# A change to a kernel

A Trainium2 kernel in Tile for eight cores. Each change is traced through the code before it is run; then its result is given, and at the end why.

## The inputs

From the reference program:

~~~python
kernel_name = 'mk_conv_preact_d2_conv_nhwc256_f8c1e7'
~~~

The reference program's inputs, by name, type and shape, before any split over the cores:

~~~text
x: bfloat16 [1, 128, 256, 256]
L0_conv_ln_w: bfloat16 [128, 256, 256]
L0_conv_ln_b: bfloat16 [128, 256, 256]
L0_conv_wq: bfloat16 [256, 128]
L0_conv_wk: bfloat16 [256, 128]
L0_conv_wv: bfloat16 [256, 128]
L0_conv_wb: bfloat16 [4, 128]
L0_conv_wg_w: bfloat16 [256, 128]
L0_conv_wg_b: bfloat16 [256]
L0_conv_wrep_w: bfloat16 [128, 256]
L0_conv_wrep_b: bfloat16 [128]
L1_conv_nonbatched_bias: bfloat16 [1, 8, 256, 256]
L1_conv_Wq: bfloat16 [256, 256]
L1_conv_Wk: bfloat16 [256, 256]
L1_conv_Wv: bfloat16 [256, 256]
L1_conv_Wg: bfloat16 [256, 256]
L1_conv_gating_bias: bfloat16 [256]
L1_conv_Wo: bfloat16 [256, 256]
L1_conv_bo: bfloat16 [256]
~~~

## The kernel

This version passes the check below. Lines that stand in the diff are not repeated here, as marked.

~~~python
import concourse.bass as bass
import concourse.tile as tile
from concourse import mybir
from concourse.libnrt import ArmIdentity
from concourse.masks import make_identity
from concourse.kernels.custom_comms.mesh import (
    tile_mesh_allgather_device,
    tile_mesh_alltoall_device,
)
from concourse.kernels.custom_comms.operand import get_peer_info
dt = mybir.dt
ACT = mybir.ActivationFunctionType
ALU = mybir.AluOpType
AX = mybir.AxisListType
BF, FH, F32, FR = dt.bfloat16, dt.float16, dt.float32, dt.float32r
GROUPS = [list(range(8))]
CORE3 = ("core_a", "core_b", "hbm")
ROWS = 32
CH = 16
def input_shard_spec():
    return {
        "x": (None, None, CORE3, None),
        "L0_conv_ln_w": (None, CORE3, None),
        "L0_conv_ln_b": (None, CORE3, None),
    }
def kernel(tc, ins, outs):
# ... lines 27 to 33 stand in the diff
        ones_b = cp.tile([128, 128], BF, name="ones_b")
        ones_n = cp.tile([128, 128], BF, name="ones_n")
        POOL.memset(ones_n[:], 2.0**-18)
        DVE.memset(ones_b[:], 1.0)
        make_identity(nc, id_b[:])
        make_identity(nc, id_h[:])
        shift = cp.tile([128, 1], F32, name="shift")
        DVE.memset(shift[:], -20.0)
        shift1 = cp.tile([128, 1], F32, name="shift1")
        DVE.memset(shift1[:], 20.0)
        w1 = {n: cp.tile([128, 2, 256], BF, name="w1_" + n) for n in ("q", "k", "v", "g", "o")}
        nbT = cp.tile([128, 8, 2, 256], BF, name="nbT")
        gb1 = cp.tile([128, 2], F32, name="gb1")
        bo1 = cp.tile([128, 2], F32, name="bo1")
# ... lines 48 to 53 stand in the diff
            tc.psum_pool(name="ps0", bufs=1) as ps,
        ):
            def bank(shape, dtype=F32, name="m"):
                return ps.tile(shape, dtype, name=name, tag="m", bufs=4)
            def pair_bank(shape, name="S"):
                return ps.tile(shape, F32, name=name, tag="S", bufs=2)
            x = lp.tile([128, ROWS, 256], BF, name="x")
# ... lines 61 to 69 stand in the diff
            wvT = lp.tile([128, 4, 65], FR, name="wvT")
            wrT = lp.tile([128, 2, 128], BF, name="wrT")
            raw = {}
            for n in ("wv", "wg_w", "wq", "wk"):
                raw[n] = lp.tile([128, 2, 128], BF, name="raw_" + n)
# ... lines 75 to 93 stand in the diff
                xc = x[:, 2 * t : 2 * t + 2].rearrange("p r j -> p (r j)")
                if t % 2:
                    SC.activation(sq[:], xc, ACT.Square)
                else:
                    DVE.tensor_tensor(sq[:], xc, xc, ALU.mult)
                PE.matmul(acc[0][:], ones_n[:], xc, start=t == 0, stop=t == 15)
                PE.matmul(acc[1][:], ones_n[:], sq[:], start=t == 0, stop=t == 15)
            st = lp.tile([128, 64], F32, name="st")
            for a in range(2):
                DVE.tensor_reduce(
                    st[:, 32 * a : 32 * a + 32],
                    acc[a][:].rearrange("p (r g e) -> p g r e", r=2, e=8),
                    AX.XY,
                    ALU.add,
# ... lines 108 to 113 stand in the diff
                for t in range(2):
                    PE.transpose(pt[:, t * 128 : t * 128 + 128], raw[n][:, t], id_b[:])
                if n == "wv":
                    DVE.tensor_copy(wvT[:, :, :64], pt[:].rearrange("p (h c) -> p h c", h=4))
                else:
                    DVE.tensor_scalar(dst[:], pt[:], sc, None, ALU.mult)
            pt = bank([128, 4], BF)
            PE.transpose(pt[:], raw["wb"][:], id_b[:4, :4])
            DVE.tensor_copy(wvT[:, :, 64], pt[:])
            pt = bank([128, 2, 128], BF)
            wrp = lp.tile([128, 4, 64], BF, name="wrp")
            DVE.tensor_copy(wrp[:], raw["wr"][:].rearrange("o (c h) -> o h c", h=4))
            for t in range(2):
                PE.transpose(pt[:, t], wrp[:, 2 * t : 2 * t + 2].rearrange("o h c -> o (h c)"), id_b[:])
            DVE.tensor_copy(wrT[:], pt[:])
            tot = lp.tile([128, 64], F32, name="tot")
            DVE.tensor_reduce(tot[:], stall[:].rearrange("p r f -> p f r"), AX.X, ALU.add)
            mean, ex2 = tot[:, :32], tot[:, 32:]
            var = lp.tile([128, 32], F32, name="var")
            u = lp.tile([128, 32], F32, name="u")
            ratio = lp.tile([128, 32], F32, name="ratio")
            lnv = lp.tile([128, 1], F32, name="lnv")
            ma = lp.tile([128, 32], F32, name="ma")
            DVE.tensor_tensor(var[:], mean, mean, ALU.mult)
            DVE.tensor_tensor(var[:], ex2, var[:], ALU.subtract)
            DVE.tensor_scalar(u[:], var[:], 1e-5, None, ALU.add)
            DVE.reciprocal(ratio[:], u[:])
            DVE.tensor_tensor(ratio[:], ratio[:], var[:], ALU.mult)
# ... lines 142 to 187 stand in the diff
                tc, ball[:], bloc[:].rearrange("p t h r -> p (t h r)"), "R p f -> S p R f", replica_groups=GROUPS
            )
            POOL.memset(vx[:, :, :, :, 64:65], 2.0)
            for n, key in (("q", "Wq"), ("k", "Wk"), ("v", "Wv"), ("g", "Wg"), ("o", "Wo")):
                rw = wp.tile([128, 2, 256], BF, name="rw")
                nc.sync.dma_start(rw[:], ins["L1_conv_" + key][:, :].rearrange("(t p) c -> p t c", p=128))
                pt = bank([128, 2, 2, 128], BF)
# ... lines 195 to 203 stand in the diff
                    for t in range(2):
                        PE.transpose(
                            pt[:, kt, 128 * t : 128 * t + 128], rn[:, t, 128 * kt : 128 * kt + 128], id_b[:]
                        )
# ... lines 208 to 234 stand in the diff
                pg = bank([128, 512], name="pg")
                PE.matmul(
                    pg[:], wgT[:, 128 * g : 128 * g + 128], xl[:, 512 * rr : 512 * rr + 512], start=True, stop=True
                )
                SC.activation(gts[rr][:, g], pg[:], ACT.Tanh, bias=gb0h[:, g : g + 1], scale=0.5)
            def project(rr, part):
                if part == 0:
                    qs[rr] = qk[:, 0, rr % 2]
                    ks[rr] = qk[:, 1, rr % 2]
                g = part // 2
                w, dst = ((wqT, qs[rr]), (wkT, ks[rr]))[part % 2]
                pq = bank([128, 512], name="pq")
                PE.matmul(
                    pq[:], w[:, 128 * g : 128 * g + 128], xl[:, 512 * rr : 512 * rr + 512], start=True, stop=True
                )
                if part % 2:
                    SC.copy(dst[:, g], pq[:])
                else:
                    DVE.tensor_copy(dst[:, g], pq[:])
            def scores(u):
# ... lines 255 to 261 stand in the diff
                        PE.matmul(
# ... lines 263 to 274 stand in the diff
                if g == 0:
                    os_[r] = wp.tile([128, 2, 4, 64], FH, name="o")
                O = bank([128, 2, 2, 65], name="O")
                for qt in range(2):
                    for b in range(2):
                        for kt in range(2):
                            PE.matmul(
                                O[:, qt, b],
                                P[:, b, kt, 128 * qt : 128 * qt + 128],
                                vx[:, r, kt, 2 * g + b],
                                start=kt == 0,
                                stop=kt == 1,
                            )
                rec = recs[:, u].rearrange("p (t b) -> p t b", t=2)
                DVE.reciprocal(rec, O[:, :, :, 64])
                DVE.tensor_tensor(
                    os_[r][:, :, 2 * g : 2 * g + 2],
                    O[:, :, :, :64],
                    rec.unsqueeze(3).to_broadcast([128, 2, 2, 64]),
                    ALU.mult,
                )
            def turn(r):
                o = os_.pop(r)
                oT = bank([128, 2, 256], FH, name="oT")
                for g in range(2):
                    for qt in range(2):
                        PE.transpose(
                            oT[:, g, 128 * qt : 128 * qt + 128],
                            o[:, qt, 2 * g : 2 * g + 2].rearrange("p h c -> p (h c)"),
                            id_h[:],
                        )
                ogs[r] = wp.tile([128, 2, 256], FH, name="og")
                DVE.scalar_tensor_tensor(
                    ogs[r][:], gts[r // 2][:, :, 256 * (r % 2) : 256 * (r % 2) + 256], 1.0, oT[:], ALU.add, ALU.mult
                )
            def finish_row(r):
                og = ogs.pop(r)
                y = bank([128, 2, 128], name="y")
                for jt in range(2):
                    js = slice(128 * jt, 128 * jt + 128)
                    PE.matmul(y[:, jt], og[:, 0, js], wrT[:, 0], start=True, stop=False)
# ... lines 316 to 329 stand in the diff
            for rr in range(4):
                for g in range(2):
                    gate(rr, g)
            for u in range(N0 + 4):
                if u + 1 < N0:
                    scores(u + 1)
                if u // 4 + 1 < ROWS // 2:
                    project(u // 4 + 1, u % 4)
                if u % 2 == 1 and u // 4 + 4 < ROWS // 2:
                    gate(u // 4 + 4, u % 4 // 2)
                if 0 <= u - 1 < N0:
                    average(u - 1)
                if u % 2 == 1 and 0 <= u // 2 - 1 < ROWS:
# ... lines 343 to 348 stand in the diff
            tc.psum_pool(name="ps1", bufs=1) as ps,
# ... lines 350 to 362 stand in the diff
                DVE.bn_aggr(mv[:, jt], bn2[:, jt].rearrange("p q s -> p (q s)"))
            DVE.tensor_tensor(tmp[:], mv[:, :, 0], mv[:, :, 0], ALU.mult)
            DVE.tensor_tensor(mv[:, :, 1], mv[:, :, 1], tmp[:], ALU.add)
            mva = lp.tile([128, 8, 4], F32, name="mva")
# ... lines 367 to 379 stand in the diff
            PE.matmul(pst[:].rearrange("p a b -> p (a b)"), blk[:], ms[:], start=True, stop=True)
            gs = lp.tile([128, 2, 2], F32, name="gs")
            DVE.tensor_copy(gs[:], pst[:])
            rj = lp.tile([128, 2], F32, name="rj")
            DVE.tensor_tensor(rj[:], gs[:, :, 0], gs[:, :, 0], ALU.mult)
# ... lines 385 to 449 stand in the diff
                    return n // 4, (n // 2) % 2, n % 2
                def project(c2, part):
                    if part == 0:
                        qs[c2] = wp.tile([128, 2, 2, 256], FH, name="qT1", bufs=3)
                        ks[c2] = wp.tile([128, 2, 2, 256], FH, name="kT1", bufs=3)
                        gs_[c2] = wp.tile([128, 2, 2, 256], FH, name="gT1", bufs=3)
                    if part < 6:
                        n, dst = (("q", qs[c2]), ("k", ks[c2]), ("g", gs_[c2]))[part // 2]
                        e = part % 2
                        pq = bank([128, 512], name="pq")
                        for jt in range(2):
                            PE.matmul(
                                pq[:],
                                w1[n][:, jt, 128 * e : 128 * e + 128],
                                xn[:, jt, 2 * c2 : 2 * c2 + 2].rearrange("p c i -> p (c i)"),
                                start=jt == 0,
                                stop=jt == 1,
                            )
                        d = dst[:, e].rearrange("p c i -> p (c i)")
                        if n == "q":
                            SC.activation(d, pq[:], ACT.Copy, scale=32.0**-0.5)
                        elif n == "k":
                            SC.copy(d, pq[:])
                        else:
# ... lines 474 to 479 stand in the diff
                                PE.matmul(
                                    pv[:, it],
                                    xn[:, jt, c, 128 * it : 128 * it + 128],
                                    w1["v"][:, jt],
                                    start=jt == 0,
                                    stop=jt == 1,
                                )
                        SC.copy(V[:, c, :, :, :32], pv[:].rearrange("p t (h d) -> p t h d", h=8))
                def scores(n1, n2):
                    two = n2 is not None and 0 <= n2 < N1
                    one = n1 is not None and n1 < N1
                    S1, S2 = [None] * 2, [None] * 2
                    if two:
                        c, g, hp = where(n2)
                        for b in range(2):
                            S2[b] = ps.tile([128, 2, 256], F32, name="S2", tag="S2", bufs=3)
                            if b == 0:
                                PE.matmul(S2[b][:], id_b[:], nbT[:, 4 * g + 2 * hp + b], start=True, stop=False)
                        Ms = Mss[n2 // 2]
                        for b in range(2):
                            pp = slice(32 * (2 * hp + b), 32 * (2 * hp + b) + 32)
                            PE.matmul(
                                S2[b][:],
                                ones_b[pp, :],
                                Ms[pp].unsqueeze(1).to_broadcast([32, 2, 256]),
                                start=b == 1,
                                stop=False,
                                tile_position=(32 * (2 * hp + b), 0),
                            )
                    if one:
                        for b in range(2):
                            S1[b] = ps.tile([128, 2, 256], F32, name="S1", tag="S1", bufs=2)
                    for t in range(2):
                        if one:
                            c, g, hp = where(n1)
                            for b in range(2):
                                pp = slice(32 * (2 * hp + b), 32 * (2 * hp + b) + 32)
                                PE.matmul(
                                    S1[b][:, t],
                                    qs[c // 2][pp, g, c % 2, 128 * t : 128 * t + 128],
                                    ks[c // 2][pp, g, c % 2],
                                    start=True,
                                    stop=True,
                                    tile_position=(32 * (2 * hp + b), 0),
                                )
                        if two:
                            c, g, hp = where(n2)
                            for b in range(2):
                                pp = slice(32 * (2 * hp + b), 32 * (2 * hp + b) + 32)
                                PE.matmul(
                                    S2[b][:, t],
                                    ks[c // 2][pp, g, c % 2, 128 * t : 128 * t + 128],
                                    qs[c // 2][pp, g, c % 2],
                                    start=False,
                                    stop=t == 1,
                                    tile_position=(32 * (2 * hp + b), 0),
                                )
                    if two:
                        P = Ps[n2] = wp.tile([128, 2, 2, 256], BF, name="P1", bufs=5)
                        SC.activation(P[:, 1], S2[1][:], ACT.Exp, bias=shift1[:])
                        POOL.tensor_tensor(P[:, 1], P[:, 1], nbT[:, 4 * g + 2 * hp + 1], ALU.mult)
                        SC.activation(P[:, 0], S2[0][:], ACT.Exp)
                    if one:
                        c, g, hp = where(n1)
                        m = Mp[(n1 // 2) % 4]
                        for b in range(2):
                            DVE.tensor_reduce(m[:, :, 2 * hp + b, 0], S1[b][:], AX.X, ALU.max, negate=True)
                def turn_max(G):
                    MT = bank([128, 256], BF, name="MT")
                    m = Mp[G % 4]
                    for qt in range(2):
                        PE.transpose(
                            MT[:, 128 * qt : 128 * qt + 128], m[:, qt].rearrange("p h e -> p (h e)"), id_b[:]
                        )
                    Mss[G] = wp.tile([128, 256], BF, name="Ms")
                    SC.copy(Mss[G][:], MT[:])
                def average(n):
                    c, g, hp = where(n)
                    P = Ps.pop(n)
                    if g == 0 and hp == 0:
                        os_[c] = wp.tile([128, 2, 256], FH, name="o1")
                    if hp == 0:
                        Os[n // 2] = bank([128, 2, 4, 33], name="O")
                    O = Os[n // 2]
                    for qt in range(2):
                        for b in range(2):
                            for kt in range(2):
                                PE.matmul(
                                    O[:, qt, 2 * hp + b],
                                    P[:, b, kt, 128 * qt : 128 * qt + 128],
                                    V[:, c, kt, 4 * g + 2 * hp + b],
                                    start=kt == 0,
                                    stop=kt == 1,
                                )
                    if hp == 1:
                        rec = wp.tile([128, 2, 4], F32, name="rec1")
                        DVE.reciprocal(rec[:], O[:, :, :, 32])
                        DVE.tensor_tensor(
                            os_[c][:, :, 128 * g : 128 * g + 128].rearrange("p t (h d) -> p t h d", h=4),
                            O[:, :, :, :32],
                            rec[:].unsqueeze(3).to_broadcast([128, 2, 4, 32]),
                            ALU.mult,
                        )
                def turn(c):
                    o = os_.pop(c)
                    oT = bank([128, 2, 256], FH, name="oT")
                    for g in range(2):
                        for qt in range(2):
                            PE.transpose(
                                oT[:, g, 128 * qt : 128 * qt + 128], o[:, qt, 128 * g : 128 * g + 128], id_h[:]
                            )
                    ogs[c] = wp.tile([128, 2, 256], FH, name="og1")
# ... lines 592 to 600 stand in the diff
                        PE.matmul(y[:, it], og[:, 0, isl], w1["o"][:, 0], start=True, stop=False)
                        PE.matmul(y[:, it], og[:, 1, isl], w1["o"][:, 1], start=False, stop=False)
                        for jt in range(2):
                            PE.matmul(
                                y[:, it, 128 * jt : 128 * jt + 128],
                                Xr[:, jt, c, isl],
                                id_h[:],
# ... lines 608 to 616 stand in the diff
                    scores(n + 4, n + 1)
                    if n % 2 == 0 and 0 <= n // 2 + 1 < 2 * CH:
                        turn_max(n // 2 + 1)
                    k = n + 4
                    if k // 8 + 1 < CH // 2:
                        project(k // 8 + 1, k % 8)
                    if 0 <= n - 1 < N1:
                        average(n - 1)
                    if n >= 4:
                        c = n // 4 - 1
                        if n % 4 == 1:
# ... lines 628 to 631 stand in the diff
~~~

## The check

Each version is built for the chip and then run in the instruction-level simulator with its race detector on. The run must end, and the outputs must be finite and agree with the reference within bounds. A version can fail by a data race, a semaphore race, a deadlock, NaN or inf, wrong values, a read of memory that it has not written, or a refusal by the build. The simulator fills memory that was never written with NaN and refuses most reads of bytes that still belong to an earlier tile. Tile gives a tile its slot at its first write; tiles of one tag take their slots in the order in which the code first writes them, while other ready work may be reordered; a deadlock over slots is found when the kernel is built.

## Change 1, to the kernel above

~~~diff
--- before.py
+++ after.py
@@ -27,7 +27,7 @@
     nc = tc.nc
     out = outs[0]
     PE, DVE, SC, POOL = nc.tensor, nc.vector, nc.scalar, nc.gpsimd
-    stage = nc.dram_tensor("gather_stage", [8, 8, 128, 1024], BF)
+    stage = nc.dram_tensor("gather_stage", [8, CH, 256, 256], BF)
     with tc.sbuf_pool(name="const", bufs=1) as cp:
         id_b = cp.tile([128, 128], BF, name="id_b")
         id_h = cp.tile([128, 128], FH, name="id_h")
@@ -48,6 +48,18 @@
         bn2 = cp.tile([128, 2, 8, 6], F32, name="bn2")
         recs = cp.tile([128, 2 * ROWS, 4], F32, name="recs")
         lw = cp.tile([128, ROWS, 256], BF, name="lw", tag="A")
+        X = cp.tile([128, 2, 8, 2, CH, 16], FH, name="X")
+        blk = cp.tile([128, 128], F32, name="blk")
+        blk3 = blk[:].rearrange("p (g e) -> p g e", e=8)
+        POOL.memset(blk[:], 1.0 / 64.0)
+        POOL.affine_select(out=blk3, in_=blk3, compare_op=ALU.is_ge, fill=0.0, base=0,
+                           pattern=[[-8, 16], [0, 8]], channel_multiplier=1)
+        POOL.affine_select(out=blk3, in_=blk3, compare_op=ALU.is_ge, fill=0.0, base=7,
+                           pattern=[[8, 16], [0, 8]], channel_multiplier=-1)
+        Mp = [cp.tile([128, 2, 4, 32], BF, name=f"Mp{a}") for a in range(4)]
+        for m in Mp:
+            POOL.memset(m[:], 0.0)
+        dummy = cp.tile([128, 2], F32, name="dummy")
         with (
             tc.sbuf_pool(name="l0", bufs=1) as lp,
             tc.sbuf_pool(name="l0w", bufs=2) as wp,
@@ -61,9 +73,9 @@
             lb = lp.tile([128, ROWS, 256], BF, name="lb", tag="B")
             for t in range(8):
                 nc.sync.dma_start(x[:, 4 * t : 4 * t + 4], ins["x"][0, :, 4 * t : 4 * t + 4])
-            warm = bank([128, 128], name="warm")
+            warm = bank([128, 512], name="warm")
             for t in range(30):
-                PE.matmul(warm[:], ones_b[:], ones_b[:], start=True, stop=True)
+                PE.matmul(warm[:, :128], ones_b[:], ones_b[:], start=True, stop=True)
             wqT = lp.tile([128, 256], FR, name="wqT")
             wkT = lp.tile([128, 256], FR, name="wkT")
             wgT = lp.tile([128, 256], FR, name="wgT")
@@ -75,19 +87,11 @@
                 nc.sync.dma_start(raw[n][:], ins["L0_conv_" + n][:, :].rearrange("(t p) c -> p t c", p=128))
             raw["wb"] = lp.tile([4, 128], BF, name="raw_wb")
             nc.sync.dma_start(raw["wb"][:], ins["L0_conv_wb"][:, :])
-            for t in range(2):
-                rs = slice(16 * t, 16 * t + 16)
-                nc.sync.dma_start(lw[:, rs], ins["L0_conv_ln_w"][:, rs])
-            for t in range(2):
-                rs = slice(16 * t, 16 * t + 16)
-                nc.sync.dma_start(lb[:, rs], ins["L0_conv_ln_b"][:, rs])
+            nc.sync.dma_start(lw[:, :16], ins["L0_conv_ln_w"][:, :16])
             raw["wr"] = lp.tile([128, 256], BF, name="raw_wr")
-            nc.sync.dma_start(raw["wr"][:], ins["L0_conv_wrep_w"][:, :])
             gb0 = lp.tile([128, 2], BF, name="gb0")
-            nc.sync.dma_start(gb0[:], ins["L0_conv_wg_b"][:].rearrange("(t p) -> p t", p=128))
             gb0h = lp.tile([128, 2], F32, name="gb0h")
             rb0 = lp.tile([128, 128], BF, name="rb0")
-            nc.sync.dma_start(rb0[:], ins["L0_conv_wrep_b"][:].partition_broadcast(128))
             acc = [bank([128, 512], name=f"acc{a}") for a in range(2)]
             for t in range(16):
                 sq = wp.tile([128, 512], BF, name="sq", bufs=3)
@@ -108,6 +112,14 @@
                 )
             stall = lp.tile([128, 8, 64], F32, name="stall", tag="ga")
             tile_mesh_allgather_device(tc, stall[:], st[:], "R p f -> S p R f", replica_groups=GROUPS)
+            DVE.tensor_copy(lw[:, 16:24, :8], stall[:, :, :8])
+            nc.sync.dma_start(lw[:, 16:], ins["L0_conv_ln_w"][:, 16:])
+            for t in range(2):
+                rs = slice(16 * t, 16 * t + 16)
+                nc.sync.dma_start(lb[:, rs], ins["L0_conv_ln_b"][:, rs])
+            nc.sync.dma_start(raw["wr"][:], ins["L0_conv_wrep_w"][:, :])
+            nc.sync.dma_start(gb0[:], ins["L0_conv_wg_b"][:].rearrange("(t p) -> p t", p=128))
+            nc.sync.dma_start(rb0[:], ins["L0_conv_wrep_b"][:].partition_broadcast(128))
             DVE.tensor_scalar(gb0h[:], gb0[:], 0.5, None, ALU.mult)
             for n, dst, sc in (("wv", None, 1.0), ("wg_w", wgT, 1.0), ("wq", wqT, 0.125), ("wk", wkT, 1.0)):
                 pt = bank([128, 256], BF)
@@ -142,46 +154,64 @@
             DVE.tensor_reduce(lnv[:], ratio[:], AX.X, ALU.add)
             DVE.tensor_scalar(lnv[:], lnv[:], 1.0 / 32.0, 1e-5, ALU.mult, ALU.add)
             SC.activation(u[:], u[:], ACT.Sqrt, scale=lnv[:])
+            SC.activation(dummy[:], u[:, :2], ACT.Exp, scale=0.0)
             DVE.reciprocal(u[:], u[:])
             DVE.scalar_tensor_tensor(ma[:], mean, -1.0, u[:], ALU.mult, ALU.mult)
             xl = lp.tile([128, ROWS * 256], FR, name="xl")
             xl3 = xl[:].rearrange("p (r j) -> p r j", j=256)
             vx = lp.tile([128, ROWS, 2, 4, 65], FH, name="vx")
             bloc = lp.tile([128, 2, 4, ROWS], FH, name="bloc")
+            def normalise(g):
+                js = slice(8 * g, 8 * g + 8)
+                if g % 3 == 1:
+                    t1 = wp.tile([128, ROWS, 8], F32, name="t1p", bufs=3)
+                    SC.activation(t1[:], x[:, :, js], ACT.Identity, bias=ma[:, g : g + 1], scale=u[:, g : g + 1])
+                    POOL.tensor_tensor(t1[:], t1[:], lw[:, :, js], ALU.mult)
+                    POOL.tensor_tensor(xl3[:, :, js], t1[:], lb[:, :, js], ALU.add)
+                else:
+                    t1 = wp.tile([128, ROWS, 8], F32, name="t1", bufs=3)
+                    DVE.scalar_tensor_tensor(
+                        t1[:], x[:, :, js], mean[:, g : g + 1], lw[:, :, js], ALU.subtract, ALU.mult
+                    )
+                    DVE.scalar_tensor_tensor(
+                        xl3[:, :, js], t1[:], u[:, g : g + 1], lb[:, :, js], ALU.mult, ALU.add
+                    )
+                wb = bank([128, 256], name="warm1")
+                PE.matmul(wb[:], wqT[:, :128], xl3[:, :, js], start=True, stop=True)
+            def values(jt, r):
+                single = r % 4 == 2
+                if single:
+                    pvs = [bank([128, 260], name="pv1") for q in range(2)]
+                else:
+                    pv = pair_bank([128, 2, 512], name="pv")
+                    pvs = [pv[:, q, :260] for q in range(2)]
+                for q in range(2):
+                    k0 = 256 * (r + q) + 128 * jt
+                    PE.matmul(
+                        pvs[q][:] if single else pvs[q],
+                        xl[:, k0 : k0 + 128],
+                        wvT[:].rearrange("p h c -> p (h c)"),
+                        start=True,
+                        stop=True,
+                    )
+                if single:
+                    for q in range(2):
+                        dst = vx[:, r + q, jt].rearrange("p h c -> p (h c)")
+                        if jt == 1:
+                            DVE.tensor_copy(dst, pvs[q][:])
+                        else:
+                            SC.copy(dst, pvs[q][:])
+                else:
+                    SC.copy(vx[:, r : r + 2, jt].rearrange("p q h c -> p q (h c)"), pv[:, :, :260])
+            for g in range(16):
+                normalise(g)
+            for r in range(0, ROWS, 2):
+                values(0, r)
+            for g in range(16, 32):
+                normalise(g)
+            for r in range(0, ROWS, 2):
+                values(1, r)
             for jt in range(2):
-                for g in range(16 * jt, 16 * jt + 16):
-                    js = slice(8 * g, 8 * g + 8)
-                    if g % 3 == 1:
-                        t1 = wp.tile([128, ROWS, 8], F32, name="t1p", bufs=3)
-                        SC.activation(
-                            t1[:], x[:, :, js], ACT.Identity, bias=ma[:, g : g + 1], scale=u[:, g : g + 1]
-                        )
-                        POOL.tensor_tensor(t1[:], t1[:], lw[:, :, js], ALU.mult)
-                        POOL.tensor_tensor(xl3[:, :, js], t1[:], lb[:, :, js], ALU.add)
-                    else:
-                        t1 = wp.tile([128, ROWS, 8], F32, name="t1", bufs=3)
-                        DVE.scalar_tensor_tensor(
-                            t1[:], x[:, :, js], mean[:, g : g + 1], lw[:, :, js], ALU.subtract, ALU.mult
-                        )
-                        DVE.scalar_tensor_tensor(
-                            xl3[:, :, js], t1[:], u[:, g : g + 1], lb[:, :, js], ALU.mult, ALU.add
-                        )
-                for r in range(0, ROWS, 2):
-                    pv = pair_bank([128, 2, 512], name="pv")
-                    for q in range(2):
-                        k0 = 256 * (r + q) + 128 * jt
-                        PE.matmul(
-                            pv[:, q, :260],
-                            xl[:, k0 : k0 + 128],
-                            wvT[:].rearrange("p h c -> p (h c)"),
-                            start=True,
-                            stop=True,
-                        )
-                    dst = vx[:, r : r + 2, jt].rearrange("p q h c -> p q (h c)")
-                    if jt == 1 and r % 4 == 2:
-                        DVE.tensor_copy(dst, pv[:, :, :260])
-                    else:
-                        SC.copy(dst, pv[:, :, :260])
                 DVE.tensor_copy(bloc[:, jt], vx[:, :, jt, :, 64].rearrange("p r h -> p h r"))
             ball = lp.tile([128, 8, 256], FH, name="ball", tag="ga")
             tile_mesh_allgather_device(
@@ -195,9 +225,9 @@
                 for jt in range(2):
                     for t in range(2):
                         PE.transpose(pt[:, jt, t], rw[:, t, 128 * jt : 128 * jt + 128], id_b[:])
-                DVE.tensor_copy(w1[n][:], pt[:].rearrange("p j t e -> p j (t e)"))
+                SC.copy(w1[n][:], pt[:].rearrange("p j t e -> p j (t e)"))
             for h in range(8):
-                rn = wp.tile([128, 2, 256], BF, name="rn")
+                rn = wp.tile([128, 2, 256], BF, name="rn", bufs=3)
                 nc.sync.dma_start(rn[:], ins["L1_conv_nonbatched_bias"][0, h].rearrange("(t p) k -> p t k", p=128))
                 pt = bank([128, 2, 256], BF)
                 for kt in range(2):
@@ -208,27 +238,32 @@
                 if h % 2:
                     SC.activation(nbT[:, h], pt[:], ACT.Exp)
                 else:
-                    DVE.tensor_copy(nbT[:, h], pt[:])
+                    SC.copy(nbT[:, h], pt[:])
             gbr = lp.tile([128, 4], BF, name="gbr")
             nc.sync.dma_start(gbr[:, :2], ins["L1_conv_gating_bias"][:].rearrange("(t p) -> p t", p=128))
             nc.sync.dma_start(gbr[:, 2:], ins["L1_conv_bo"][:].rearrange("(t p) -> p t", p=128))
             DVE.tensor_scalar(gb1[:], gbr[:, :2], 0.5, None, ALU.mult)
             DVE.tensor_copy(bo1[:], gbr[:, 2:])
-            biasT = lp.tile([128, 2, 2, 256], FH, name="biasT")
-            biasE = lp.tile([128, 2, 2, 256], BF, name="biasE")
+            biasT = lp.tile([128, 2, 256], FH, name="biasT")
+            biasE = lp.tile([128, 4, 2, 256], BF, name="biasE")
             for h in range(4):
                 src = ball[:].rearrange("p R (t h r) -> p h t R r", t=2, h=4)[:, h]
-                if h % 2:
+                if h:
                     for t in range(2):
-                        SC.activation(
-                            biasE[:, h // 2, t].rearrange("p (R r) -> p R r", R=8), src[:, t], ACT.Exp
-                        )
-                else:
-                    DVE.tensor_copy(biasT[:, h // 2].rearrange("p t (R r) -> p t R r", R=8), src)
-            x1 = cp.tile([128, 8, 2, CH, ROWS], FH, name="x1", tag="A")
+                        SC.activation(biasE[:, h, t].rearrange("p (R r) -> p R r", R=8), src[:, t], ACT.Exp)
+                else:
+                    DVE.tensor_copy(biasT[:].rearrange("p t (R r) -> p t R r", R=8), src)
+            x1 = cp.tile([128, 2, 8, 2, CH, 16], FH, name="x1", tag="A")
             N0 = 2 * ROWS
             qs, ks, gts, Ps, os_, ogs = {}, {}, {}, {}, {}, {}
             qk = lp.tile([128, 2, 2, 2, 512], FR, name="qk", tag="B")
+            def swap(h):
+                tile_mesh_alltoall_device(
+                    tc,
+                    X[:, h].rearrange("p s j c i -> p s (j c i)"),
+                    x1[:, h].rearrange("p s j c i -> p s (j c i)"),
+                    replica_groups=GROUPS,
+                )
             def gate(rr, g):
                 if g == 0:
                     gts[rr] = wp.tile([128, 2, 512], FH, name="gT", bufs=6)
@@ -255,7 +290,8 @@
                 r, g = u // 2, u % 2
                 qT, kT, c0 = qs[r // 2], ks[r // 2], 256 * (r % 2)
                 S = pair_bank([128, 2, 2, 256])
-                PE.matmul(S[:, 0], id_h[:], biasT[:, g], start=True, stop=False)
+                if g == 0:
+                    PE.matmul(S[:, 0], id_h[:], biasT[:], start=True, stop=False)
                 for kt in range(2):
                     for b in range(2):
                         pp = slice(64 * b, 64 * b + 64)
@@ -263,12 +299,14 @@
                             S[:, b, kt],
                             kT[pp, g, c0 + 128 * kt : c0 + 128 * kt + 128],
                             qT[pp, g, c0 : c0 + 256],
-                            start=b == 1,
-                            stop=b == 1 or kt == 1,
+                            start=b + g > 0,
+                            stop=b + g > 0 or kt == 1,
                         )
                 Ps[u] = wp.tile([128, 2, 2, 256], BF, name="P", bufs=4)
                 SC.activation(Ps[u][:], S[:], ACT.Exp, bias=shift[:])
-                POOL.tensor_tensor(Ps[u][:, 1], Ps[u][:, 1], biasE[:, g], ALU.mult)
+                POOL.tensor_tensor(Ps[u][:, 1], Ps[u][:, 1], biasE[:, 2 * g + 1], ALU.mult)
+                if g == 1:
+                    DVE.tensor_tensor(Ps[u][:, 0], Ps[u][:, 0], biasE[:, 2], ALU.mult)
             def average(u):
                 r, g = u // 2, u % 2
                 P = Ps.pop(u)
@@ -316,14 +354,14 @@
                     PE.matmul(y[:, jt], og[:, 1, js], wrT[:, 1], start=False, stop=False)
                     PE.matmul(y[:, jt], x[:, r, js], id_b[:], start=False, stop=True)
                 DVE.tensor_tensor(
-                    x1[:, :, :, :, r].rearrange("p s t c -> p t s c"),
+                    x1[:, r // 16, :, :, :, r % 16].rearrange("p s t c -> p t s c"),
                     y[:].rearrange("p t (s c) -> p t s c", s=8),
                     rb0[:].rearrange("p (s c) -> p s c", s=8).unsqueeze(1).to_broadcast([128, 2, 8, 16]),
                     ALU.add,
                 )
                 if r % 4 == 3:
                     for jt in range(2):
-                        DVE.bn_stats(bn2[:, jt, r // 4], x1[:, :, jt, :, r - 3 : r + 1])
+                        DVE.bn_stats(bn2[:, jt, r // 4], x1[:, r // 16, :, jt, :, r % 16 - 3 : r % 16 + 1])
             for part in range(4):
                 project(0, part)
             scores(0)
@@ -343,6 +381,11 @@
                     turn(u // 2 - 1)
                 if u % 2 == 0 and 0 <= u // 2 - 2 < ROWS:
                     finish_row(u // 2 - 2)
+                    if u // 2 - 2 == 15:
+                        swap(0)
+            for _ in range(20):
+                wb = bank([128, 512], name="warm2")
+                PE.matmul(wb[:], id_b[:], nbT[:, 0], start=True, stop=True)
         with (
             tc.sbuf_pool(name="l1", bufs=1) as lp,
             tc.sbuf_pool(name="l1w", bufs=2) as wp,
@@ -350,13 +393,6 @@
         ):
             def bank(shape, dtype=F32, name="m"):
                 return ps.tile(shape, dtype, name=name, tag="m", bufs=3)
-            blk = lp.tile([128, 128], F32, name="blk")
-            blk3 = blk[:].rearrange("p (g e) -> p g e", e=8)
-            POOL.memset(blk[:], 1.0 / 64.0)
-            POOL.affine_select(out=blk3, in_=blk3, compare_op=ALU.is_ge, fill=0.0, base=0,
-                               pattern=[[-8, 16], [0, 8]], channel_multiplier=1)
-            POOL.affine_select(out=blk3, in_=blk3, compare_op=ALU.is_ge, fill=0.0, base=7,
-                               pattern=[[8, 16], [0, 8]], channel_multiplier=-1)
             mv = lp.tile([128, 2, 2], F32, name="mv")
             tmp = lp.tile([128, 2], F32, name="tmp")
             for jt in range(2):
@@ -367,13 +403,7 @@
             tile_mesh_allgather_device(
                 tc, mva[:], mv[:].rearrange("p a b -> p (a b)"), "R p f -> S p R f", replica_groups=GROUPS
             )
-            X = lp.tile([128, 8, 2, CH, ROWS], FH, name="X")
-            tile_mesh_alltoall_device(
-                tc,
-                X[:].rearrange("p s j c i -> p s (j c i)"),
-                x1[:].rearrange("p s j c i -> p s (j c i)"),
-                replica_groups=GROUPS,
-            )
+            swap(1)
             ms = lp.tile([128, 4], F32, name="ms")
             DVE.tensor_reduce(ms[:], mva[:].rearrange("p r f -> p f r"), AX.X, ALU.add)
             pst = bank([128, 2, 2])
@@ -385,65 +415,61 @@
             DVE.tensor_tensor(rj[:], gs[:, :, 1], rj[:], ALU.subtract)
             DVE.tensor_scalar(rj[:], rj[:], 1e-5, None, ALU.add)
             SC.activation(rj[:], rj[:], ACT.Sqrt)
+            SC.activation(dummy[:], rj[:], ACT.Exp, scale=0.0)
             DVE.reciprocal(rj[:], rj[:])
+            V = lp.tile([128, CH, 2, 8, 33], FH, name="V")
+            DVE.memset(V[:, :, :, :, 32:33], 2.0)
             xn = lp.tile([128, 2, CH, 256], FH, name="xn")
-            for jt in range(2):
-                for c in range(CH):
-                    DVE.tensor_scalar(
-                        xn[:, jt, c].rearrange("p (s i) -> p s i", s=8),
-                        X[:, :, jt, c],
-                        gs[:, jt, 0:1],
-                        rj[:, jt : jt + 1],
-                        ALU.subtract,
-                        ALU.mult,
-                    )
             Xr = lp.tile([128, 2, CH, 256], FH, name="Xr")
             for c in range(CH):
                 for jt in range(2):
-                    POOL.tensor_scalar(
-                        Xr[:, jt, c].rearrange("p (s i) -> p s i", s=8), X[:, :, jt, c], bo1[:, jt : jt + 1], None, ALU.add
-                    )
-            V = lp.tile([128, CH, 2, 8, 33], FH, name="V")
-            POOL.memset(V[:, :, :, :, 32:33], 2.0)
-            Mp = [lp.tile([128, 2, 4, 32], BF, name=f"Mp{a}") for a in range(4)]
-            for m in Mp:
-                POOL.memset(m[:], 0.0)
+                    for h in range(2):
+                        DVE.tensor_scalar(
+                            xn[:, jt, c].rearrange("p (s h i) -> p s h i", s=8, h=2)[:, :, h],
+                            X[:, h, :, jt, c],
+                            gs[:, jt, 0:1],
+                            rj[:, jt : jt + 1],
+                            ALU.subtract,
+                            ALU.mult,
+                        )
             with tc.collective(replica_groups=GROUPS, shared_outs=[stage[:]], sems=8) as cc:
                 pas = {a.logical: a.pa for a in (ArmIdentity(k, n=128) for k in range(128))}
-                def exchange(q, ot):
-                    for arm in tc.SwitchCoreId([mybir.EngineType.Pool, mybir.EngineType.SP], n=128):
+                blocks = [(0, 3)] + [(c, c + 2) for c in range(3, 15, 2)] + [(15, 16)]
+                block_of = {c: b for b, (lo, hi) in enumerate(blocks) for c in range(lo, hi)}
+                def arms():
+                    for arm in tc.SwitchCoreId([mybir.EngineType.Pool], n=128):
                         rank = arm.logical % 8
-                        base = arm.logical - rank
+                        yield arm, rank, arm.logical - rank
+                def send(c, ot):
+                    for arm, rank, base in arms():
                         if rank:
-                            if q < 8:
-                                to = get_peer_info(arm.pa, pas[base])
-                                cc.remote_dma(
-                                    stage[rank, q],
-                                    ot[:].rearrange("p c t j -> p (c t j)"),
-                                    remote_sem=cc.sems[q],
-                                    pid=to.peer_pid,
-                                    routing_id=to.peer_routing_id,
-                                    dma_engine_mask=to.peer_dma_mask,
-                                )
+                            to = get_peer_info(arm.pa, pas[base])
+                            cc.remote_dma(
+                                stage[rank, c].rearrange("(t p) j -> p t j", p=128),
+                                ot[:],
+                                remote_sem=cc.sems[block_of[c]],
+                                pid=to.peer_pid,
+                                routing_id=to.peer_routing_id,
+                                dma_engine_mask=to.peer_dma_mask,
+                            )
                         else:
-                            if q == 0:
+                            if c == 0:
                                 cc.wait_entry_barrier(synchronizes=[stage[:]])
-                            if q < 8:
-                                nc.sync.dma_start(
-                                    out[0, 2 * q : 2 * q + 2].rearrange("c (t p) j -> p c t j", p=128), ot[:]
-                                )
-                            if q >= 1:
-                                n = sum(
-                                    get_peer_info(pas[base + j], pas[base]).peer_dma_mask.bit_count()
-                                    for j in range(1, 8)
-                                )
-                                cc.wait_inc(cc.sems[q - 1], n, acquire=[stage[:, q - 1]])
-                                for j in range(1, 8):
-                                    c0 = CH * j + 2 * (q - 1)
-                                    nc.sync.dma_start(
-                                        out[0, c0 : c0 + 2].rearrange("c (t p) j -> p c t j", p=128),
-                                        stage[j, q - 1].rearrange("p (c t j) -> p c t j", c=2, t=2),
-                                    )
+                            nc.gpsimd.dma_start(out[0, c].rearrange("(t p) j -> p t j", p=128), ot[:])
+                def collect(b):
+                    lo, hi = blocks[b]
+                    for arm, rank, base in arms():
+                        if rank == 0:
+                            n = (hi - lo) * sum(
+                                get_peer_info(pas[base + j], pas[base]).peer_dma_mask.bit_count() for j in range(1, 8)
+                            )
+                            cc.wait_inc(cc.sems[b], n, acquire=[stage[:, lo:hi]])
+                            nc.gpsimd.dma_start(
+                                out[0].rearrange("(r c) i j -> r c i j", r=8)[1:8, lo:hi].rearrange(
+                                    "r c i j -> r (c i j)"
+                                ),
+                                stage[1:8, lo:hi].rearrange("r c i j -> r (c i j)"),
+                            )
                 N1 = 4 * CH
                 qs, ks, gs_, Mss, Ps, Os, os_, ogs, ots = {}, {}, {}, {}, {}, {}, {}, {}, {}
                 def where(n):
@@ -474,6 +500,15 @@
                             SC.activation(d, pq[:], ACT.Tanh, bias=gb1[:, e : e + 1], scale=0.5)
                     else:
                         c = 2 * c2 + part - 6
+                        for jt in range(2):
+                            for h in range(2):
+                                POOL.tensor_scalar(
+                                    Xr[:, jt, c].rearrange("p (s h i) -> p s h i", s=8, h=2)[:, :, h],
+                                    X[:, h, :, jt, c],
+                                    bo1[:, jt : jt + 1],
+                                    None,
+                                    ALU.add,
+                                )
                         pv = bank([128, 2, 256], name="pv")
                         for it in range(2):
                             for jt in range(2):
@@ -592,9 +627,7 @@
                     DVE.scalar_tensor_tensor(ogs[c][:], gs_[c // 2][:, :, c % 2], 1.0, oT[:], ALU.add, ALU.mult)
                 def finish_channel(c):
                     og = ogs.pop(c)
-                    if c % 2 == 0:
-                        ots[c // 2] = wp.tile([128, 2, 2, 256], BF, name="ot")
-                    ot = ots[c // 2]
+                    ot = wp.tile([128, 2, 256], BF, name="ot", bufs=3)
                     y = bank([128, 2, 256], name="y")
                     for it in range(2):
                         isl = slice(128 * it, 128 * it + 128)
@@ -608,9 +641,8 @@
                                 start=False,
                                 stop=jt == 1,
                             )
-                    SC.copy(ot[:, c % 2], y[:])
-                    if c % 2 == 1:
-                        exchange(c // 2, ots.pop(c // 2))
+                    SC.copy(ot[:], y[:])
+                    send(c, ot)
                 for part in range(8):
                     project(0, part)
                 for n in range(-4, N1 + 4):
@@ -628,4 +660,6 @@
                             turn(c)
                         elif n % 4 == 2:
                             finish_channel(c)
-                exchange(8, None)
+                        elif n % 4 == 0 and c >= 1 and (c == CH or block_of[c] != block_of[c - 1]):
+                            collect(block_of[c - 1])
+                collect(7)
~~~

### Trace

1. Hunks in diff order.
   - `stage` becomes `[8, CH, 256, 256]`.
   - `X`, `blk`, `Mp` move to `cp`; `dummy` is new.
   - `warm` becomes 512 wide.
   - The `lw`, `lb`, `wr`, `gb0`, `rb0` loads are split or moved behind the first allgather, with a small copy into `lw`.
   - `dummy` Exp activations are added.
   - `normalise`/`values` replace the `jt` loop, with `warm1` and `pv1` on tag `m`.
   - `w1` and even `nbT` copies go to ScalarE; `rn` gets 3 slots.
   - `biasT`/`biasE` are reshaped; `scores` changes its start flags and gains a DVE multiply.
   - `x1` gains a half index; `swap(0)` and `swap(1)` replace one alltoall; `warm2` matmuls are added.
   - `xn`, `Xr`, `V` are refilled differently.
   - `exchange` becomes `send` and `collect` over blocks.

2. Moved loads. `DVE.tensor_copy(lw[:, 16:24, :8], stall[:, :, :8])` is [128,8,8] on both sides, and `stall` is filled by the allgather just above. The DMA into `lw[:, 16:]` then overwrites all those bytes, 16 rows of 256. Could a reader see the copied statistics? The first reader is `normalise(0)`, later in code, and Tile tracks write-after-write and read-after-write. `gb0` is read by `gb0h` after its new load; `raw["wr"]` and `rb0` are read later still. Every moved load precedes its first read.

3. Space in the first phase, in bytes per partition.
   - `cp`: four squares 1024, shifts 64, `w1` 5120, `nbT` 8192, `gb1`+`bo1` 64, `bn2` 384, `recs` 1024, tag A 16384, `X` 16384, `blk` 512, `Mp` 2048, `dummy` 32: 51232.
   - `lp`: `x` 16384, tag B 16384, three weights 3072, `wvT` 1056, `wrT` 512, raws 2048+256+512, `gb0` and `gb0h` 64, `rb0` 256, `st` 256, tag ga 4096, `wrp` 512, `tot` 256, five small 544, `xl` 32768, `vx` 33280, `bloc` 512, `gbr` 32, `biasT` 1024, `biasE` 4096: 117920.
   - `wp`: `sq` 3072, `t1p` 3072, `t1` 3072, `rw` 2048, `rn` 3072, `gT` 12288, `P` 8192, `o` 2048, `og` 2048: 38912.
   - Sum 208064. The Trainium skill's SBUF page gives 224 KiB less 16 KiB, about 208 KiB. About 4,700 bytes remain, unless a library call takes scratch that the lines do not show. The new tiles fit.

4. PSUM. Tag `m` has 4 banks and tag `S` two slots of 4 KiB, so 8 in all. `warm1` is 1 KiB, `pv1` 1040 bytes, `warm2` 2 KiB; each fits one bank. In the second phase 3+2+3 banks are unchanged.

5. `PE.matmul(wb[:], wqT[:, :128], xl3[:, :, js], ...)`: both operands are FR, partitions 128, moving 32×8 = 256 columns, output 256 columns. The output is two-dimensional and the moving operand three-dimensional. `warm2` does likewise: 512 against `nbT[:, 0]` of 2×256. Would the build refuse unequal ranks? The element counts agree, the access patterns express it, and the Trainium skill does not say that ranks must match; this stays a small risk. The results are never read; `wqT` is written by the weight loop and `js` by the lines above.

6. `values`. For r=0 a pair bank is used and evacuated with `pv[:, :, :260]`. For r=2 two `m` banks are first written q=0 then q=1, then each copied to `vx[:, r + q, jt]`, 4×65 = 260. The last is r=30, with r+q=31. Could a slot cycle form? Each `warm1` slot needs only its own matmul, and each `pv1` only a copy that depends on its matmul, so tag order can always advance. `bloc` reads column 64 after both halves, and the POOL memset to 2.0 follows it.

7. Bias heads. `biasE[:, 0]` is unwritten; the reads are `2 * g + 1` (1 and 3) and `biasE[:, 2]`, all written for h=1..3. Head 0 goes through `biasT` only for g=0. For g=0, b=0 the identity matmul starts the bank and both kt add. For b=1, or g=1, `start=b + g > 0` makes each kt start alone. Does kt=1's start destroy kt=0? The PSUM page says that start clears bits over the bank, not data, and nothing is added to kt=0 afterwards. The two row tiles b=0 and b=1 write different banks, S[:,0] and S[:,1]. The probabilities of heads 1, 2 and 3 are each multiplied once by exp(bias): right values.

8. `x1` halves. 2·8·2·16·16 elements at 2 bytes are 16384, the size of `lw` in tag A, whose last reads are in `normalise`. Row 15 writes half 0 slot 15; row 16 writes half 1 slot 0. `bn_stats` at r=19 reads `[:, 1, :, jt, :, 0:4]`, written by rows 16–19. `swap(0)` follows `finish_row(15)`, after all of half 0; later rows touch only half 1. `X` has its own place in `cp`, so early remote arrivals cannot meet an older tile there. `swap(1)` follows row 31.

9. Unpacking. `xn[...]` split as (s h i) gives pixel 32s+16h+i, matching row 16h+i of rank s. Source and target are [128,8,16]. `Xr` for channel c is now made in `project` parts 6 and 7. Channels 0 and 1 come before the loop. Channel 15 is c2=7, part 7, at k=55, n=51; `finish_channel(15)` comes at n=66. The V memset and V copies cover columns 32 and 0–31. `Mp` zeros from `cp` persist, since the reduce writes only element 0. `dummy` is exp(0·finite), never read.

10. `send`. `blocks` is (0,3), six pairs 3–15, (15,16): 8 blocks on 8 semaphores. `stage[rank, c]` as [128,2,256] matches `ot`. Rank 0 runs the entry barrier at c=0 and writes its own `out[0, c]` from Pool, with no cast: `ot` is BF as before.

11. `collect`. c=3 at n=16 calls block 0; channel 2 was sent at n=14. c=5 (n=24) calls block 1; c=15 at n=64 calls block 6, after channel 14 at n=62. `c == CH` is never reached, and the final `collect(7)` covers channel 15, sent at n=66. The count is (hi−lo) times the old per-DMA sum, since each peer now sends hi−lo DMAs on that semaphore. Does sharing permit an early pass? Only the complete total satisfies it, since no further DMA uses that semaphore; the DMA page's warning about a shared semaphore concerns partial totals.

12. Can rank 0's Pool stall the gang? Other ranks wait on rank 0 only for the entry barrier and for the swaps and gathers, which its own `X` needs before send 0. They reach their sends without rank 0's later progress, so each wait ends. The final copy is DRAM to DRAM, 7 rows of (hi−lo)·65536 elements, channel 16r+c on both sides. Rows are longer than 64 KiB but divide evenly; splitting is left to the builder's code, which is not printed. Pool is the only engine named in the switch and the only one issuing the DMAs; how `wait_inc` picks its engine is not printed.

13. Weighing. No certain fault was found. The riskiest new access is the stage read in `collect`, closed by `cc.wait_inc(cc.sems[b], n, acquire=[stage[:, lo:hi]])` with the scaled count. Remaining doubt sits in builder checks: unequal ranks in the warm matmuls and the long DRAM copy. The forecast is that the version passes.

Verdict before the run: it passes the check (chance of passing: 77 in 100).

### Result

The version passed the check.

## Why change 1 passed

A near version deadlocked:

~~~text
concourse.bass_interp.DeadlockException: Deadlock detected!
 Core 0 deadlocked waiting for Sem134 (DMASW0_88), sem=64 is_ge 80 in instruction I-33264
 Core 0 deadlocked waiting for Sem97 (barrier_Pool_Activation_PE_DVE_SP_release), sem=0 is_ge 1 in instruction I-23743
~~~

From that version to this one (the hunks that bear on the fault; 2 others are left out):

~~~diff
--- before.py
+++ after.py
@@ -456,14 +457,17 @@
                                 cc.wait_entry_barrier(synchronizes=[stage[:]])
                             nc.gpsimd.dma_start(out[0, c].rearrange("(t p) j -> p t j", p=128), ot[:])
-                def collect(c):
+                def collect(b):
+                    lo, hi = blocks[b]
                     for arm, rank, base in arms():
                         if rank == 0:
-                            n = sum(
+                            n = (hi - lo) * sum(
                                 get_peer_info(pas[base + j], pas[base]).peer_dma_mask.bit_count() for j in range(1, 8)
                             )
-                            cc.wait_inc(cc.sems[c], n, acquire=[stage[:, c]])
+                            cc.wait_inc(cc.sems[b], n, acquire=[stage[:, lo:hi]])
                             nc.gpsimd.dma_start(
-                                out[0].rearrange("(r c) i j -> c r (i j)", r=8)[c, 1:8],
-                                stage[1:8, c].rearrange("r i j -> r (i j)"),
+                                out[0].rearrange("(r c) i j -> r c i j", r=8)[1:8, lo:hi].rearrange(
+                                    "r c i j -> r (c i j)"
+                                ),
+                                stage[1:8, lo:hi].rearrange("r c i j -> r (c i j)"),
                             )
                 N1 = 4 * CH
@@ -642,5 +646,5 @@
                 for part in range(8):
                     project(0, part)
-                for n in range(-4, N1 + 5):
+                for n in range(-4, N1 + 4):
                     scores(n + 4, n + 1)
                     if n % 2 == 0 and 0 <= n // 2 + 1 < 2 * CH:
@@ -657,5 +661,5 @@
                         elif n % 4 == 2:
                             finish_channel(c)
-                        elif n % 4 == 0 and c >= 1:
-                            collect(c - 1)
-                collect(CH - 1)
+                        elif n % 4 == 0 and c >= 1 and (c == CH or block_of[c] != block_of[c - 1]):
+                            collect(block_of[c - 1])
+                collect(7)
~~~

The easiest place to break was the number of times each arrival count is announced. `cc.wait_inc` only declares a gain, and the later read of the `acquire=` buffer waits for it, so a repeated call demands a second set of arrivals.

In the near version, `range(-4, N1 + 5)` reaches n=68. There c = 68//4 − 1 = 16, so `collect(c - 1)` is `collect(15)`. `collect(CH - 1)` then calls `collect(15)` again. Each peer sends channel 15 once, so `cc.sems[15]` gains n, while the second copy from `stage` needs 2n. That DMA is never issued.

The message fits. Core 0 would issue 16 own-channel copies and 17 collections, 33 Pool DMAs. If these take eight lanes in turn, the 33rd is the fifth on `DMASW0`: 5·16 = 80 wanted, 64 present. The lane assignment is likely, not printed. The other wait, on the barrier release, is likely its consequence; the message does not show the link.

Here the loop ends at n=67. Blocks 0 to 6 are collected at n = 16, 24, 32, 40, 48, 56, 64, and `collect(7)` comes once after it. With `(hi - lo)` in the count, every announced gain is sent exactly once. The rule comes from settled tool behaviour and the code's loop bounds.

On a chip. No chip run of this version is shown, and a pass in the simulator leaves that open.

The trace in hindsight. Step 11 decided it: it ran the block calls, found `c == CH` unreachable, and matched the scaled count to the sends, so each of the eight blocks is collected once. The byte totals recount to 51232, 117920 and 38912, in all 208064, leaving about 4,700. The doubts about unequal ranks in the warm matmuls and about the long DRAM copy are settled for the build and simulator only. Step 12 left open how `wait_inc` picks its engine: by default it executes nothing and holds no engine. Its claim about what other ranks wait for rested partly on unprinted library code.

To carry over. When the loop bounds or the trailing call around a declared arrival count change, list every call by slot and check that the total announced on each semaphore equals what the peers send, since one repeated collection waits for ever.
